# Conditioned transformer layer with attention, a shared expert and top-two routed experts

A Trainium2 kernel in Tile, and a series of changes to it. Each change is traced through the code, then its result is given.

The kernel computes modulation rows, an attention part and a second normalisation for 16 token tiles of 128 rows, then a shared expert and two routed experts per token. Every normalised token row is scattered into hbuf by expert, and block_table turns the expert counts into a table of 128-row blocks, each with an expert number (tbl row 0) and a start row (tbl row 1), and puts their total in nblk. A software pipeline loads a block's rows and weights at offsets held in SP registers, runs gate, up and down products on the PE through PSUM, and stores the result to ybuf; the first NB0 = 32 blocks run always, the others under runtime conditions on the total. At the end gather fetches two rows per token from ybuf through yrows and they are weighted and added to the residual. Tile slots (three per weight tag in wpool, two per tag in rpool) and the semaphores that Tile derives from reads and writes order the engines.

## The inputs

The reference program's inputs, by name, type and shape:

~~~text
L0_attn_X: float32 [2, 1024, 512]
L0_attn_W_in: float32 [512, 1536]
L0_attn_b_in: float32 [1536]
L0_attn_W_out: float32 [512, 512]
L0_attn_b_out: float32 [512]
L0_attn_gamma: float32 [512]
L0_attn_beta: float32 [512]
L0_ffn_gate_w: float32 [512, 8]
L0_ffn_w_gate: float32 [8, 512, 352]
L0_ffn_w_up: float32 [8, 512, 352]
L0_ffn_w_down: float32 [8, 352, 512]
L0_ffn_sw_gate: float32 [512, 704]
L0_ffn_sw_up: float32 [512, 704]
L0_ffn_sw_down: float32 [704, 512]
L0_c: float32 [2, 512]
L0_wmod: float32 [512, 3072]
~~~

## The kernel

This version passes the check below. Parts that the changes do not touch are left out, as marked.

~~~python
from contextlib import ExitStack
import concourse.bass as bass
import concourse.tile as tile
from concourse import mybir
from concourse.masks import make_identity
from concourse._compat import with_exitstack
FP = mybir.dt.float32
I32 = mybir.dt.int32
U32 = mybir.dt.uint32
AF = mybir.ActivationFunctionType
ALU = mybir.AluOpType
AX = mybir.AxisListType
PSUM = bass.MemoryType.PSUM
DRAM = bass.MemoryType.DRAM
SP = mybir.EngineType.SP
P = 128
EPS = 1e-5
HALF = 0.5
@with_exitstack
def kernel_body(
    ctx: ExitStack,
    tc: tile.TileContext,
    x: bass.AP,
    w_in: bass.AP,
    b_in: bass.AP,
    w_out: bass.AP,
    b_out: bass.AP,
    cols: bass.AP,
    gate_w: bass.AP,
    w_gate: bass.AP,
    w_up: bass.AP,
    w_down: bass.AP,
    sw_gate: bass.AP,
    sw_up: bass.AP,
    sw_down: bass.AP,
    c_t: bass.AP,
    wmod: bass.AP,
    rope: bass.AP,
    out: bass.AP,
):
    nc = tc.nc
    B, S, D = x.shape
    E, _, H = w_gate.shape
    KC = D // P
    NJ = S // P
    NT = B * NJ
    NS = NT // 4
    SPB = NS // B
    TOK = NT * P
    HS = sw_gate.shape[1]
    NF = HS // P
    HP = P // 2
    if HS != NF * P + HP or KC * H != 2 * HS or NF != 5:
        raise ValueError("the shared expert is laid out for five chunks and a half")
    ROT = D // 2
    HCH = [(h0, min(P, H - h0)) for h0 in range(0, H, P)]
    NH = len(HCH)
    FULL = H // P
    TOPK = 2
    R = TOK + P
    NB = (TOPK * TOK + E * (P - 1)) // P
    NB0 = TOPK * TOK // P
    xf = x.rearrange("b s d -> (b s) d").rearrange("(g j p) d -> g p j d", j=4, p=P)
    of = out.rearrange("b s d -> (b s) d").rearrange("(t p) d -> t p d", p=P)
    wi = w_in.rearrange("(k p) n -> p k n", p=P)
    wm = wmod.rearrange("(k p) n -> p k n", p=P)
    const = ctx.enter_context(tc.tile_pool(name="const", bufs=1))
    xpool = ctx.enter_context(tc.tile_pool(name="xpool", bufs=3))
    act = ctx.enter_context(tc.tile_pool(name="act", bufs=1))
    gtp = ctx.enter_context(tc.tile_pool(name="gtp", bufs=1))
    small = ctx.enter_context(tc.tile_pool(name="small", bufs=3))
    psums = ExitStack()
    ps_mm = psums.enter_context(tc.tile_pool(name="ps_mm", bufs=3, space=PSUM))
    ps_tr = psums.enter_context(tc.tile_pool(name="ps_tr", bufs=2, space=PSUM))
    ps_sh = psums.enter_context(tc.tile_pool(name="ps_sh", bufs=3, space=PSUM))
    dram = ctx.enter_context(tc.tile_pool(name="dram", bufs=1, space=DRAM))
    hbuf = dram.tile([E * R + P, D], FP, name="hbuf")
    hlin = dram.tile([NT, P, D], FP, name="hlin")
    ybuf = dram.tile([NB * P, D], FP, name="ybuf")
    xres = dram.tile([4, P, D], FP, name="xres")
    mods = dram.tile([6, B, D], FP, name="mods")
    def mm_ps(name):
        return ps_mm.tile([P, 512], FP, tag="mm", name=name)
    def tr_ps(name):
        return ps_tr.tile([P, 512], FP, tag="tr", name=name)
    def sh_ps(name):
        return ps_sh.tile([P, 512], FP, tag="sh", name=name)
    def act_tile(home, name):
        return act.tile([P, KC, 512], FP, tag=f"act{home}", name=name)
    ident = const.tile([P, P], FP, name="ident")
    make_identity(nc, ident)
    eps_t = const.tile([P, 1], FP, name="eps_t")
    nc.gpsimd.memset(eps_t, EPS)
    ones_t = const.tile([P, P], FP, name="ones_t")
    nc.gpsimd.memset(ones_t, 1.0)
    before_t = const.tile([P, P], FP, name="before_t")
# ... lines 97 to 105 left out
    def ramp(shape, pattern, name, base=0, channel=0):
        t = const.tile(shape, FP, name=name)
        nc.gpsimd.iota(
            t,
            pattern=pattern,
            base=base,
            channel_multiplier=channel,
            allow_small_or_imprecise_dtypes=True,
        )
        return t
    ex_no = ramp([P, E], [[1, E]], "ex_no")
    ex_row = ramp([P, E], [[R, E]], "ex_row")
    ex_end = ramp([P, E], [[R, E]], "ex_end", channel=1)
    rows_b = ramp([P, TOK // P], [[P, TOK // P]], "rows_b")
    blk_no = ramp([1, NB], [[1, NB]], "blk_no")
    blk_row = ramp([1, NB], [[P, NB]], "blk_row")
    upto = const.tile([P, E, E], FP, name="upto")
    nc.gpsimd.memset(upto, 0.0)
    for e in range(E):
        nc.gpsimd.memset(upto[:, e, 0 : e + 1], 1.0)
    csb = const.tile([P, KC, B], FP, name="csb")
    nc.sync.dma_start(csb, c_t)
    colsb = const.tile([P, 3, KC], FP, name="colsb")
    nc.sync.dma_start(colsb, cols)
    def load_mod(m, home):
        t = act_tile(home, f"wmod{m}")
        nc.sync.dma_start(t, wm[:, :, m * D : (m + 1) * D])
        return t
    xs = [None] * NS
    def load_x(g):
        t = xpool.tile([P, 4, D], FP, tag="x", name=f"x{g}")
        xs[g] = t
        for j0, j1 in ((0, 1), (1, 4)) if g == 0 else ((0, 4),):
            nc.sync.dma_start(t[:, j0:j1], xf[g][:, j0:j1])
            yield
    attn = ExitStack()
    late = attn.enter_context(tc.tile_pool(name="late", bufs=1, side="right"))
    ln = attn.enter_context(tc.tile_pool(name="ln", bufs=2, side="right"))
    early = ExitStack()
    epool = early.enter_context(tc.tile_pool(name="early", bufs=1))
    kvp = early.enter_context(tc.tile_pool(name="kvp", bufs=2))
# ... lines 147 to 151 left out
    w_kv = epool.tile([P, 2, KC, D], FP, name="w_kv")
    for i in range(2):
        nc.sync.dma_start(w_kv[:, i], wi[:, :, (i + 1) * D : (i + 2) * D])
    b_kv = epool.tile([P, 2 * D], FP, name="b_kv")
    nc.sync.dma_start(b_kv, b_in[D : 3 * D].partition_broadcast(P))
    R2 = ROT // 2
    cs = epool.tile([P, NJ, 2, R2], FP, name="cs")
# ... lines 159 to 163 left out
    w_o = late.tile([P, KC, D], FP, name="w_o")
# ... lines 165 to 168 left out
    b_o = late.tile([P, D], FP, name="b_o")
    nc.sync.dma_start(b_o, b_out.partition_broadcast(P))
    gw = const.tile([P, KC, E], FP, name="gw")
    nc.sync.dma_start(gw, gate_w.rearrange("(k p) e -> p k e", p=P))
    wm_gb = load_mod(5, 0)
    sig_c = const.tile([P, KC, B], FP, name="sig_c")
    nc.scalar.activation(sig_c, csb, AF.Sigmoid)
    CT = P // KC
    sc_pad = late.tile([P, KC, CT], FP, name="sc_pad")
    nc.gpsimd.memset(sc_pad, 0.0)
    nc.vector.tensor_mul(sc_pad[:, :, 0:B], csb, sig_c)
    pick = late.tile([P, B], FP, name="pick")
# ... lines 181 to 184 left out
    def mod_parts(m, w, t):
        ps = mm_ps(f"mod_{m}")
        for k in range(KC):
            nc.tensor.matmul(
                ps[k * CT : (k + 1) * CT, :],
                sc_pad[:, k, :],
                w[:, k, :],
                start=True,
                stop=True,
                tile_position=(0, k * CT),
            )
        nc.scalar.copy(t, ps)
    def mod_sum(m, w):
        ps = mm_ps(f"modsum_{m}")
        nc.tensor.matmul(ps[:B, :], pick, w[:, 0, :], start=True, stop=True)
        return ps[:B, :]
    def mod_add(m, w, plus):
        t = w[:B, 1, :]
        nc.vector.tensor_scalar(t, mod_sum(m, w), plus, None, ALU.add)
        nc.sync.dma_start(mods[m], t)
        return t
    def mod_gate(m, w):
        ps = mod_sum(m, w)
        t, mag = w[:B, 1, :], w[:B, 2, :]
        nc.vector.tensor_scalar(t, ps, 0.0, 2.0, ALU.is_ge, ALU.mult)
        nc.scalar.activation(mag, ps, AF.Abs)
        nc.vector.tensor_scalar(mag, mag, 0.25, None, ALU.max)
        nc.vector.scalar_tensor_tensor(t, t, 1.0, mag, ALU.subtract, ALU.mult)
        nc.sync.dma_start(mods[m], t)
    def spread(m, b, pool, tag, bufs):
        t = pool.tile([P, D], FP, tag=tag, bufs=bufs, name=f"{tag}_{b}")
        nc.sync.dma_start(t, mods[m, b].partition_broadcast(P))
        return t
    def own_parts(m, w):
        t = kvp.tile([P, D + 2 * R2], FP, tag="pr", name=f"parts_{m}")[:, 0:D]
        mod_parts(m, w, t)
        return t
    def spread_now(t, b, plus, tag):
        ps = mm_ps(f"{tag}_{b}")
        nc.tensor.matmul(
            ps, pick[:, b : b + 1].to_broadcast([P, P]), t, start=True, stop=True
        )
        row = late.tile([P, D], FP, tag=tag, bufs=B, name=f"{tag}_{b}")
        nc.scalar.activation(row, ps, AF.Identity, bias=plus)
        return row
    modT = late.tile([P, 2, KC, B], FP, name="modT")
    def turn_mod(i, raw):
        ps = tr_ps(f"modT_{i}")
        for f in range(KC):
            nc.tensor.transpose(
                ps[:, f * B : (f + 1) * B], raw[:, f * P : (f + 1) * P], ident[0:B, 0:B]
            )
        nc.vector.tensor_copy(modT[:, i].rearrange("p f b -> p (f b)"), ps[:, 0 : KC * B])
    ca1, sa, ga, cb1, sb, gb, cg, sg = ([None] * B for _ in range(8))
    zero_t = const.tile([P, 1], FP, name="zero_t")
    nc.gpsimd.memset(zero_t, 0.0)
# ... lines 241 to 249 left out
    )
    nc.vector.tensor_scalar(cs[:, :, 1, :], cs[:, :, 1, :], 1.0, None, ALU.add)
    mv1 = const.tile([P, NT, 2], FP, name="mv1")
    rs1 = const.tile([P, NT], FP, name="rs1")
    def moments(mv, rs, src, name):
        st = small.tile([P, 6], FP, tag="st", name=f"st_{name}")
        nc.vector.bn_stats(st, src)
        nc.vector.bn_aggr(mv, st)
        sd = small.tile([P, 1], FP, tag="sd", name=f"sd_{name}")
        nc.scalar.activation(sd, mv[:, 1:2], AF.Sqrt, bias=eps_t)
        nc.vector.reciprocal(rs, sd)
    def normalize(dst, src, name):
        mv = small.tile([P, 2], FP, tag="mv", name=f"mv_{name}")
        rs = small.tile([P, 1], FP, tag="rs", name=f"rs_{name}")
        moments(mv, rs, src, name)
        off = small.tile([P, 1], FP, tag="off", name=f"off_{name}")
        nc.vector.tensor_scalar(off, mv[:, 0:1], -1.0, rs, ALU.mult, ALU.mult)
        nc.scalar.activation(dst, src, AF.Identity, bias=off, scale=rs)
    def transposes(src, name):
        ps = tr_ps(f"tr_{name}")
        for f in range(KC):
            nc.tensor.transpose(
                ps[:, f * P : (f + 1) * P], src[:, f * P : (f + 1) * P], ident
            )
        return ps
    xnT = [None] * NS
    XNT_HOME = [1, 2, 5, 3]
    HT_HOME = [0, 1, 0, 5]
    if NS != 4 or B != 2:
        raise ValueError("the homes are laid out for two sequences of two groups")
    hn_of = {}
    def norm1(t):
        g, j, b = t // 4, t % 4, t // NJ
        if xs[g] is None:
            next(load_x(g))
        xt = xs[g][:, j, :]
        moments(mv1[:, t, :], rs1[:, t : t + 1], xt, f"a{t}")
        h = ln.tile([P, D], FP, tag="h", name=f"h_{t}")
# ... lines 288 to 291 left out
        hn = ln.tile([P, D], FP, tag="hn", name=f"hn_{t}")
        normalize(hn, h, f"b{t}")
        hn_of[t] = hn
    def turn1(t):
        g, j = t // 4, t % 4
        hn = hn_of.pop(t)
        if j == 0:
            xnT[g] = act_tile(XNT_HOME[g], f"xnT_{g}")
# ... lines 300 to 309 left out
    def kv_half(t, i):
        g, j = t // 4, t % 4
        if i == 0:
            fronts[t] = kvp.tile([P, 2, D], FP, tag="kv", name=f"kv_{t}")
# ... lines 314 to 323 left out
    def kv_back(t, acc):
        kv = fronts.pop(t)
        ss = small.tile([P, 2], FP, tag="ss", name=f"ss_{t}")
        sq = kvp.tile([P, D], FP, tag="sq", bufs=1, name=f"sq_{t}")
        for i in range(2):
            nc.scalar.activation(sq, kv[:, i, :], AF.Square, accum_out=ss[:, i : i + 1])
        pr = kvp.tile([P, D + 2 * R2], FP, tag="pr", name=f"pr_{t}")
# ... lines 331 to 333 left out
        cross = kvp.tile([P, 2, R2], FP, tag="cross", bufs=1, name=f"cross_{t}")
        both = kvp.tile([P, 2, R2], FP, tag="both", bufs=1, name=f"dsum_{t}")
# ... lines 336 to 342 left out
        inv = small.tile([P, 2], FP, tag="inv", name=f"inv_{t}")
        nrm = small.tile([P, 2], FP, tag="nrm", name=f"nrm_{t}")
        nc.scalar.activation(nrm, ss, AF.Sqrt)
        nc.vector.reciprocal(inv, nrm)
        w = small.tile([P, 1], FP, tag="w", name=f"w_{t}")
        nc.vector.tensor_mul(w, inv[:, 0:1], inv[:, 1:2])
        if t % NJ == 0:
            nc.vector.tensor_scalar(acc, pr, w, None, ALU.mult)
        else:
            nc.vector.scalar_tensor_tensor(acc, pr, w, acc, ALU.mult, ALU.add)
    def mix(b, acc):
        pair = acc[:, 0:ROT].rearrange("p (i two) -> p i two", two=2)
        half = kvp.tile([P, 2, R2], FP, tag="cross", bufs=1, name=f"half_{b}")
# ... lines 356 to 368 left out
        aT = small.tile([P, KC], FP, tag="aT", name=f"aT_{b}")
        RC = ROT // P
# ... lines 371 to 377 left out
    wqT = late.tile([P, KC, D], FP, name="wqT")
    def turn_wq():
        for f in range(KC):
            ps = tr_ps(f"wqT_{f}")
            for k in range(KC):
                nc.tensor.transpose(
                    ps[:, k * P : (k + 1) * P], w_q[:, k, f * P : (f + 1) * P], ident
                )
            nc.scalar.copy(wqT[:, f, :], ps)
    def one_matrix(b, aT):
        aw = act_tile((3, 2)[b], f"aw_{b}")
        for k in range(KC):
            if k % 2:
                nc.scalar.activation(
                    aw[:, k, :], w_o[:, k, :], AF.Copy, scale=aT[:, k : k + 1]
                )
            else:
                nc.vector.tensor_scalar(
                    aw[:, k, :], w_o[:, k, :], aT[:, k : k + 1], None, ALU.mult
                )
        wp = act_tile(4, f"wp_{b}")
# ... lines 399 to 421 left out
    def project(t, wp):
        g, j, b = t // 4, t % 4, t // NJ
        xt = xs[g][:, j, :]
        u = ln.tile([P, D], FP, tag="u", bufs=1, name=f"u_{t}")
# ... lines 426 to 440 left out
        if g == 0:
            nc.sync.dma_start(xres[t], xt)
    hT = [None] * NS
    hr = [None] * NT
    hrow = None
    def norm2(t):
        xh = hrow.tile([P, D], FP, tag="hr", name=f"hr_{t}")
        normalize(xh, xs[t // 4][:, t % 4, :], f"c{t}")
        hr[t] = xh
# ... lines 450 to 467 left out
    wts = const.tile([P, NT, TOPK], FP, name="wts")
    picks = const.tile([P, NT, TOPK, E], FP, name="picks")
    rowf = const.tile([P, NT, TOPK], FP, name="rowf")
    rows = const.tile([P, NT, TOPK], I32, name="rows")
    yrows = const.tile([P, NT, TOPK], I32, name="yrows")
    seen = const.tile([P, NT + 1, E], FP, name="seen")
    nc.gpsimd.memset(seen[:, 0, :], 0.0)
    def scatter(idx, src):
        ins = nc.gpsimd.indirect_dma_start(
            out=hbuf,
            out_offset=bass.IndirectOffsetOnAxis(ap=idx, axis=0),
            in_=src,
            in_offset=None,
            bounds_check=E * R + P - 1,
            oob_is_err=True,
        )
        tc.declare_no_dep(ins.ins, group="rows", reason="each row has one writer")
        tc.add_to_no_dep_group("rows", ins.ins)
    def route(g):
# ... lines 487 to 497 left out
        lg = small.tile([P, 4, E], FP, tag="lg", name=f"lgs_{g}")
        nc.vector.tensor_copy(lg.rearrange("p j e -> p (j e)"), ps[:, 0 : 4 * E])
        mx = small.tile([P, 4], FP, tag="mx", name=f"mx_{g}")
        nc.vector.tensor_reduce(mx, lg, AX.X, ALU.max)
        nc.vector.tensor_sub(lg, lg, mx.unsqueeze(2).to_broadcast([P, 4, E]))
        ex = small.tile([P, 4, E], FP, tag="ex", name=f"ex_{g}")
        nc.scalar.activation(ex, lg, AF.Exp)
        sm = small.tile([P, 4], FP, tag="sm", name=f"sm_{g}")
        nc.vector.tensor_reduce(sm, ex, AX.X, ALU.add)
        nc.vector.reciprocal(sm, sm)
        p = small.tile([P, 4, E], FP, tag="p", name=f"p_{g}")
        nc.vector.tensor_mul(p, ex, sm.unsqueeze(2).to_broadcast([P, 4, E]))
        top = small.tile([P, 4, 8], FP, tag="top", name=f"top_{g}")
        place = small.tile([P, 4, 8], U32, tag="place", name=f"place_{g}")
        for j in range(4):
            nc.vector.max(top[:, j, :], p[:, j, :])
            nc.vector.max_index(place[:, j, :], top[:, j, :], p[:, j, :])
        nc.vector.tensor_copy(wts[:, t0 : t0 + 4, :], top[:, :, 0:TOPK])
        no = small.tile([P, 4, TOPK], FP, tag="no", name=f"no_{g}")
        nc.vector.tensor_copy(no, place[:, :, 0:TOPK])
        pick = picks[:, t0 : t0 + 4]
        for s in range(TOPK):
            nc.vector.tensor_tensor(
                pick[:, :, s, :],
# ... lines 522 to 525 left out
        both = small.tile([P, 4, E], FP, tag="both", name=f"both_{g}")
# ... lines 527 to 530 left out
    def place_rows(g, both):
# ... lines 532 to 543 left out
        rk = small.tile([P, 4, E], FP, tag="rk", name=f"rk_{g}")
        nc.vector.tensor_tensor(
            rk,
            ps[:, 0 : 4 * E].rearrange("p (j e) -> p j e", e=E),
            ex_row.unsqueeze(1).to_broadcast([P, 4, E]),
            ALU.add,
        )
        at = small.tile([P, 4, TOPK, E], FP, tag="at", name=f"at_{g}")
        for s in range(TOPK):
            nc.vector.tensor_mul(at[:, :, s, :], picks[:, t0 : t0 + 4, s, :], rk)
        nc.vector.tensor_reduce(rowf[:, t0 : t0 + 4, :], at, AX.X, ALU.add)
        nc.vector.tensor_copy(rows[:, t0 : t0 + 4, :], rowf[:, t0 : t0 + 4, :])
        for j in range(4):
            src = hr[t0 + j]
            if g < NS - 1:
                src = hrow.tile([P, D], FP, tag="again", bufs=1, name=f"again_{t0 + j}")
                nc.sync.dma_start(src, hlin[t0 + j])
            for s in range(TOPK):
                scatter(rows[:, t0 + j, s : s + 1], src)
    tbl = const.tile([1, 2, NB], I32, name="tbl")
    nblk = const.tile([1, 1], I32, name="nblk")
    def block_table():
        zeros_t = hrow.tile([P, D], FP, tag="hr", name="zeros_t")
        nc.gpsimd.memset(zeros_t, 0.0)
        nc.sync.dma_start(hbuf[E * R : E * R + P, :], zeros_t)
        for i in range(NB0, NB):
            nc.sync.dma_start(ybuf[i * P : (i + 1) * P, :], zeros_t)
        ps = tr_ps("count")
        nc.tensor.matmul(ps[:, 0:E], ones_t, seen[:, NT, :], start=True, stop=True)
        cnt = table.tile([P, E], FP, name="cnt")
        nc.vector.tensor_copy(cnt, ps[:, 0:E])
        end = table.tile([P, E], FP, name="end")
        nc.vector.tensor_add(end, cnt, ex_end)
        endi = table.tile([P, E], I32, name="endi")
        nc.vector.tensor_copy(endi, end)
        for e in range(E):
            scatter(endi[:, e : e + 1], zeros_t)
        M = TOK // P
        more = table.tile([P, E, M], FP, name="more")
        nc.vector.tensor_tensor(
            more,
            cnt.unsqueeze(2).to_broadcast([P, E, M]),
            rows_b.unsqueeze(1).to_broadcast([P, E, M]),
            ALU.is_gt,
        )
        nball = table.tile([P, E], FP, name="nball")
        nc.vector.tensor_reduce(nball, more, AX.X, ALU.add)
        cu = table.tile([P, E, E], FP, name="cu")
        nc.vector.tensor_mul(cu, upto, nball.unsqueeze(1).to_broadcast([P, E, E]))
        cumall = table.tile([P, E], FP, name="cumall")
        nc.vector.tensor_reduce(cumall, cu, AX.X, ALU.add)
        nb, cum = nball[0:1, :], cumall[0:1, :]
        past = table.tile([1, NB, E], FP, name="past")
        nc.vector.tensor_tensor(
            past,
            blk_no.unsqueeze(2).to_broadcast([1, NB, E]),
            cum.unsqueeze(1).to_broadcast([1, NB, E]),
            ALU.is_ge,
        )
        be = table.tile([1, NB], FP, name="be")
        nc.vector.tensor_reduce(be, past, AX.X, ALU.add)
        nc.vector.tensor_mul(past, past, nb.unsqueeze(1).to_broadcast([1, NB, E]))
        st = table.tile([1, NB], FP, name="st")
        nc.vector.tensor_reduce(st, past, AX.X, ALU.add)
        nc.vector.scalar_tensor_tensor(st, st, -float(P), blk_row, ALU.mult, ALU.add)
        nc.vector.scalar_tensor_tensor(st, be, float(R), st, ALU.mult, ALU.add)
        nc.vector.tensor_scalar(st, st, float(E * R), None, ALU.min)
        nc.vector.tensor_scalar(be, be, float(E - 1), None, ALU.min)
        nc.vector.tensor_copy(tbl[:, 0, :], be)
        nc.vector.tensor_copy(tbl[:, 1, :], st)
        nc.vector.tensor_copy(nblk, cum[:, E - 1 : E])
        lead = table.tile([P, E], FP, name="lead")
        nc.vector.tensor_sub(lead, cumall, nball)
        nc.vector.scalar_tensor_tensor(lead, lead, float(P), ex_row, ALU.mult, ALU.subtract)
        pk = picks.rearrange("p t s e -> p (t s) e")
        nc.vector.tensor_mul(pk, pk, lead.unsqueeze(1).to_broadcast([P, NT * TOPK, E]))
        shift = table.tile([P, NT * TOPK], FP, name="shift")
        nc.vector.tensor_reduce(shift, pk, AX.X, ALU.add)
        rf = rowf.rearrange("p t s -> p (t s)")
        nc.vector.tensor_add(rf, rf, shift)
        nc.vector.tensor_copy(yrows.rearrange("p t s -> p (t s)"), rf)
    gTs = {}
    def gate_full(dst, sg, pg, pu):
        nc.scalar.activation(sg, pg, AF.Sigmoid)
        nc.vector.tensor_mul(sg, sg, pg)
        nc.vector.tensor_mul(dst, sg, pu)
    def gate_half(gT, sg, ps):
        nc.scalar.activation(sg[:HP, :], ps[:HP, :], AF.Sigmoid)
        nc.vector.tensor_mul(sg[:HP, :], sg[:HP, :], ps[:HP, :])
        by_tile = [
            v.rearrange("p (j two q) -> p j two q", two=2, q=P)
            for v in (gT[:, NF, :], sg, ps)
        ]
        for odd in range(2):
            dst, a, u = (v[:, :, odd, :] for v in by_tile)
            nc.vector.tensor_mul(
                dst[odd * HP : (odd + 1) * HP], a[:HP], u[HP:]
            )
    def shared_chunk(n, g, wt):
        if n == 0:
            gTs[g] = gtp.tile([P, NF + 1, 512], FP, tag="gT", name=f"gT_{g}")
# ... lines 645 to 652 left out
        sgm = unit.tile([P, 512], FP, tag="sg", bufs=2, name=f"sg_{n}_{g}")
        if n < NF:
            gate_full(gTs[g][:, n, :], sgm, *pss)
        else:
            gate_half(gTs[g], sgm, pss[0])
    def chunk_weights(n):
        def fetch(w, c0, src, h0, m):
            nc.sync.dma_start(
                w[:, :, c0 : c0 + m],
                src[:, h0 : h0 + m].rearrange("(k p) h -> p k h", p=P),
            )
        a = unit.tile([P, KC, P], FP, tag="wg", bufs=2, name=f"cg_{n}")
# ... lines 665 to 668 left out
        u = unit.tile([P, KC, P], FP, tag="wu", bufs=2, name=f"cu_{n}")
# ... lines 670 to 672 left out
    def before_mix(b):
        ga[b] = spread(2, b, late, "ga", 1)
        cb1[b] = spread(4, b, late, "cb1", 1)
        sb[b] = spread(3, b, late, "sb", 1)
        cg[b], sg[b] = ca1[b], sa[b]
        nc.gpsimd.tensor_mul(cg[b], ca1[b], ga[b])
        nc.gpsimd.tensor_add(sg[b], b_o, sa[b])
    def start_acc(b):
        return kvp.tile([P, D + 2 * R2], FP, tag="acc", bufs=1, name=f"acc_{b}")
    def second_rows():
        ca1[1] = spread_now(parts_ca, 1, ones_t[:, 0:1], "ca1")
        sa[1] = spread_now(parts_sa, 1, zero_t, "sa")
    def own(m, w):
        mod_parts(m, w, w[:, 0, :])
    raws = {}
    def add(m, w, plus):
        raws[m] = mod_add(m, w, plus)
# ... lines 690 to 719 left out
    unit = units.enter_context(tc.tile_pool(name="unit", bufs=2, side="right"))
    hroom = ExitStack()
    hrow = hroom.enter_context(tc.tile_pool(name="hrow0", bufs=4, side="right"))
    wts_c = {0: chunk_weights(0), 1: chunk_weights(1)}
    both = {}
    def chunk(n):
        shared_chunk(n, 0, wts_c.pop(n))
        if n + 2 < NF + 1:
            wts_c[n + 2] = chunk_weights(n + 2)
    def logits(g):
        both[g] = route(g)
    def ranks(g):
        place_rows(g, both.pop(g))
    acc = start_acc(1)
    T = NJ
# ... lines 735 to 781 left out
    gbp = ctx.enter_context(tc.tile_pool(name="gbp", bufs=1, reuse_waits="tile"))
    gb = [spread(5, b, gbp, f"gb{b}", 1) for b in range(B)]
    wpool = ctx.enter_context(tc.tile_pool(name="wpool", bufs=3, reuse_waits="tile"))
    wp = one_matrix(1, aT)
    hroom = ExitStack()
    hrow = hroom.enter_context(
        tc.tile_pool(name="hrow1", bufs=4, side="right", reuse_waits="tile")
# ... lines 789 to 800 left out
    ranks(NS - 1)
    table = hroom.enter_context(
        tc.tile_pool(name="table", bufs=1, side="right", reuse_waits="tile")
    )
    block_table()
    hroom.close()
    attn.close()
    psums.close()
    ps_mm = ctx.enter_context(tc.tile_pool(name="ps_mm2", bufs=5, space=PSUM))
    ps_tr = ctx.enter_context(tc.tile_pool(name="ps_tr2", bufs=3, space=PSUM))
    gpool = ctx.enter_context(tc.tile_pool(name="gpool", bufs=1, side="right", reuse_waits="tile"))
    rpool = ctx.enter_context(tc.tile_pool(name="rpool", bufs=2, side="right", reuse_waits="tile"))
    def weight_tiles(name):
        return (
            wpool.tile([P, KC, H], FP, tag="wg", name=f"wg_{name}"),
            wpool.tile([P, KC, H], FP, tag="wu", name=f"wu_{name}"),
            wpool.tile([P, NH, D], FP, tag="wd", name=f"wd_{name}"),
        )
    def load_weights(tiles, srcs):
        wg, wu, wd = tiles
        nc.sync.dma_start(wg, srcs[0].rearrange("(k p) h -> p k h", p=P))
        nc.sync.dma_start(wu, srcs[1].rearrange("(k p) h -> p k h", p=P))
        nc.sync.dma_start(
            wd[:, 0:FULL, :], srcs[2][0 : FULL * P, :].rearrange("(k p) d -> p k d", p=P)
        )
        if H % P:
            nc.sync.dma_start(wd[: H % P, FULL, :], srcs[2][FULL * P : H, :])
    def shared_weights(again):
        wgu, wds = [], []
        KH = KC // 2
        for i in range(2):
            wg, wu, wd = weight_tiles(f"s{i}{again}")
            views = []
            for w, src in ((wg, sw_gate), (wu, sw_up)):
                v = w.rearrange("p k h -> p (k h)").rearrange("p (k h) -> p k h", k=KH)
                nc.sync.dma_start(
                    v, src.rearrange("(k p) h -> p k h", p=P)[:, i * KH : (i + 1) * KH, :]
                )
                views.append(v)
            wgu.append(views)
            n = 3 if i == 0 else NF - 3
            nc.sync.dma_start(
                wd[:, 0:n, :],
                sw_down[i * 3 * P : (i * 3 + n) * P, :].rearrange("(k p) d -> p k d", p=P),
            )
            wds += [wd[:, c, :] for c in range(n)]
        for half in range(2):
            nc.sync.dma_start(wd[half * HP : (half + 1) * HP, 2, :], sw_down[NF * P :, :])
        wds.append(wd[:, 2, :])
        def up_part(which, k, h0, m):
            return wgu[k // KH][which][:, k % KH, h0 : h0 + m]
        return up_part, wds
    def gated(dst, m, pg, pu, name, n):
        sg = gpool.tile([P, 512], FP, tag="sg", bufs=8, name=f"sg_{name}")
        nc.scalar.activation(sg[:m, :n], pg[:m, :n], AF.Sigmoid)
        nc.vector.tensor_mul(sg[:m, :n], sg[:m, :n], pg[:m, :n])
        nc.vector.tensor_mul(dst, sg[:m, :n], pu[:m, :n])
    def shared_up(g, up_part, between=None):
        pool = gtp if g % 2 == 0 else gpool
        gT = pool.tile([P, NF + 1, 512], FP, tag="gT", name=f"gT_{g}")
        for n in range(NF + 1):
            if n < NF:
                pss = mm_ps(f"pg_{n}_{g}"), mm_ps(f"pu_{n}_{g}")
                for i, ps in enumerate(pss):
                    for k in range(KC):
                        nc.tensor.matmul(
                            ps,
                            up_part(i, k, n * P, P),
                            hT[g][:, k, :],
                            start=(k == 0),
                            stop=(k == KC - 1),
                        )
            else:
                ps = mm_ps(f"ph_{g}")
                for k in range(KC):
                    for i in range(2):
                        nc.tensor.matmul(
                            ps[i * HP : (i + 1) * HP, :],
                            up_part(i, k, n * P, HP),
                            hT[g][:, k, :],
                            start=(k == 0),
                            stop=(k == KC - 1),
                            tile_position=(0, i * HP),
                        )
            sg = gpool.tile([P, 512], FP, tag="sg", bufs=8, name=f"sg_{n}_{g}")
            if n < NF:
                gate_full(gT[:, n, :], sg, *pss)
            else:
                gate_half(gT, sg, ps)
            if between:
                between()
        return gT
    def shared_down(g, gT, wds, use, apart=False):
        for j0 in range(0, 4, 2):
            pss = [tr_ps(f"sd_{g}_{j0 + i}") for i in range(2)]
            def chunk(i, c):
                rows = slice(i * HP, (i + 1) * HP) if c == NF else slice(0, P)
                nc.tensor.matmul(
                    pss[i],
                    gT[rows, c, (j0 + i) * P : (j0 + i + 1) * P],
                    wds[c][rows, :],
                    start=(c == 0),
                    stop=(c == NF),
                )
            if apart and j0 == 2:
                for i in range(2):
                    for c in range(NF + 1):
                        chunk(i, c)
            else:
                for i in range(2):
                    for c in range(NF):
                        chunk(i, c)
                for i in range(2):
                    chunk(i, NF)
            for i in range(2):
                use(g * 4 + j0 + i, pss[i])
    def keep_shared(t, ps):
        z = xs[t // 4][:, t % 4, :]
        a = spare[:, t % 4, :]
        nc.vector.tensor_mul(a, ps, gb[t // NJ])
        nc.gpsimd.tensor_add(z, z, a)
    def gather(t):
        ys = []
        for s in range(TOPK):
            y = gpool.tile([P, D], FP, tag="sg", bufs=8, name=f"y{s}_{t}")
            nc.gpsimd.indirect_dma_start(
                out=y,
                out_offset=None,
                in_=ybuf,
                in_offset=bass.IndirectOffsetOnAxis(ap=yrows[:, t, s : s + 1], axis=0),
                bounds_check=NB * P - 1,
                oob_is_err=True,
            )
            ys.append(y)
        return ys
    def add_routed(t):
        y0, y1 = gather(t)
        z = xs[t // 4][:, t % 4, :]
        nc.scalar.activation(y0, y0, AF.Copy, scale=wts[:, t, 0:1])
        nc.vector.scalar_tensor_tensor(y0, y1, wts[:, t, 1:2], y0, ALU.mult, ALU.add)
        nc.vector.tensor_mul(y0, y0, gb[t // NJ])
        nc.vector.tensor_add(z, z, y0)
    def add_shared(t, ps):
        a = spare[:, t % 4, :]
        nc.vector.tensor_mul(a, ps, gb[t // NJ])
        nc.vector.tensor_add(a, a, xs[t // 4][:, t % 4, :])
        nc.sync.dma_start(of[t], a)
    first = range(0, NS // 2)
    last = range(NS // 2, NS)
    spare = act_tile(4, "spare")
    xs[0] = act_tile(2, "x0_again")
    nc.sync.dma_start(xs[0], xres.rearrange("j p d -> p j d"))
    up_part, wds = shared_weights("a")
    for g in first:
        gT = gTs[0] if g == 0 else shared_up(g, up_part)
        shared_down(g, gT, wds, keep_shared)
    def block_rows(i):
        r = nc.values_load(
            tbl[0:1, 1, i : i + 1],
            engines=[SP],
            min_val=0,
            max_val=E * R,
            skip_runtime_bounds_check_because="the table holds a row of a block",
        )
        hb = rpool.tile([P, D], FP, tag="hb", name=f"hb_{i}")
        nc.sync.dma_start(hb, hbuf[bass.ds(r, P), :])
        return hb
    def block_weights(i, count=None):
        e = nc.values_load(
            tbl[0:1, 0, i : i + 1],
            engines=[SP],
            min_val=0,
            max_val=E - 1,
            skip_runtime_bounds_check_because="the table holds the number of an expert",
        )
        w = weight_tiles(f"r{i}")
        def load():
            load_weights(
                w,
                (
                    w_gate[bass.ds(e, 1)].rearrange("o d h -> (o d) h"),
                    w_up[bass.ds(e, 1)].rearrange("o d h -> (o d) h"),
                    w_down[bass.ds(e, 1)].rearrange("o h d -> (o h) d"),
                ),
            )
        if count is None:
            load()
        else:
            with tc.If(count > i):
                load()
        return w
    def block_in(i, hb):
        ps = transposes(hb, f"b{i}")
        hbT = rpool.tile([P, KC, P], FP, tag="hbT", name=f"hbT_{i}")
        nc.scalar.copy(hbT.rearrange("p k q -> p (k q)"), ps)
        return hbT
    def block_hidden(i, hbT, w):
        pg = mm_ps(f"bg_{i}")
        pu = mm_ps(f"bu_{i}")
        for ps, wt in ((pg, w[0]), (pu, w[1])):
            for k in range(KC):
                nc.tensor.matmul(
                    ps[:, :H], hbT[:, k, :], wt[:, k, :], start=(k == 0), stop=(k == KC - 1)
                )
        gt = rpool.tile([P, H], FP, tag="gt", name=f"gt_{i}")
        gated(gt, P, pg, pu, f"b{i}", H)
        return gt
    def block_turn(i, gt):
        ps = tr_ps(f"gtr_{i}")
        for c, (h0, m) in enumerate(HCH):
            nc.tensor.transpose(ps[:m, c * P : (c + 1) * P], gt[:, h0 : h0 + m], ident)
        gtT = rpool.tile([P, NH, P], FP, tag="gtT", name=f"gtT_{i}")
        if FULL:
            nc.vector.tensor_copy(
                gtT[:, 0:FULL, :].rearrange("p c q -> p (c q)"), ps[:, 0 : FULL * P]
            )
        if H % P:
            m = H % P
            nc.vector.tensor_copy(gtT[:m, FULL, :], ps[:m, FULL * P : NH * P])
        return gtT
    def block_out(i, gtT, w):
        ps = mm_ps(f"by_{i}")
        for c, (_, m) in enumerate(HCH):
            nc.tensor.matmul(
                ps, gtT[:m, c, :], w[2][:m, c, :], start=(c == 0), stop=(c == NH - 1)
            )
        y = rpool.tile([P, D], FP, tag="y", name=f"y_{i}")
        nc.scalar.copy(y, ps)
        nc.sync.dma_start(ybuf[i * P : (i + 1) * P, :], y)
    def count_on(engines):
        return nc.values_load(
            nblk[0:1, 0:1],
            engines=engines,
            min_val=NB0,
            max_val=NB,
            skip_runtime_bounds_check_because="the table counts the blocks",
        )
    EN = mybir.EngineType
    blocks = count_on([EN.PE, EN.Activation, EN.DVE, EN.SP])
    blocks_sp = count_on([EN.SP])
    hbs = {i: block_rows(i) for i in range(2)}
    weights = {i: block_weights(i) for i in range(2)}
    hbT = {0: block_in(0, hbs.pop(0))}
    turned = {}
    def finish_block(i):
        block_out(i, turned[i], weights[i])
    def block(i):
        if i + 2 < NB:
            hbs[i + 2] = block_rows(i + 2)
        if i + 2 < NB0:
            weights[i + 2] = block_weights(i + 2)
        gt = block_hidden(i, hbT.pop(i), weights[i])
        if i + 1 < NB:
            hbT[i + 1] = block_in(i + 1, hbs.pop(i + 1))
        if i > 0:
            finish_block(i - 1)
        turned[i] = block_turn(i, gt)
    for i in range(NB0):
        block(i)
        if NB0 <= i + 2 < NB:
            weights[i + 2] = block_weights(i + 2, blocks_sp)
    for i in range(NB0, NB + 1):
        if i < NB:
            with tc.If(blocks > i):
                block(i)
        with tc.If(blocks == i):
            finish_block(i - 1)
        if i + 2 < NB:
            weights[i + 2] = block_weights(i + 2, blocks_sp)
    up_part, wds = shared_weights("b")
    sums = list(range(NT))
    def next_sum():
        if sums:
            t = sums.pop(0)
            add_routed(t)
            if t < 4 * len(first):
                nc.sync.dma_start(of[t], xs[t // 4][:, t % 4, :])
    def finish(t, ps):
        add_shared(t, ps)
        next_sum()
    mids = {g: shared_up(g, up_part, next_sum) for g in last}
    for g in last:
        shared_down(g, mids[g], wds, finish, apart=(g == NS - 1))
_OUT = ((2, 1024, 512), 'float32')
def _rope(seq, rot, theta=10000.0):
    import numpy as _np
    f = _np.arange(0, rot, 2, dtype=_np.float32) / _np.float32(rot)
    inv = (_np.float32(1.0) / _np.float32(theta) ** f).astype(_np.float32)
    a = _np.arange(seq, dtype=_np.float32)[:, None] * inv[None, :]
    return _np.ascontiguousarray(_np.stack([_np.cos(a), _np.sin(a)], axis=1).astype(_np.float32))
def kernel(**inputs):
    import numpy as _np
    import concourse.bacc as _bacc
    import concourse.tile as _tile
    from concourse import mybir as _mybir
    from concourse.bass_utils import run_bass_kernel_spmd as _run
    a = {n: _np.asarray(v) for n, v in inputs.items()}
    def by_partition(v):
        return v.reshape(-1, 128).T
    D = a['L0_attn_X'].shape[2]
    arrays = {
# ... lines 1102 to 1114 left out
        'gate_w': a['L0_ffn_gate_w'],
        'w_gate': a['L0_ffn_w_gate'],
        'w_up': a['L0_ffn_w_up'],
        'w_down': a['L0_ffn_w_down'],
        'sw_gate': a['L0_ffn_sw_gate'],
        'sw_up': a['L0_ffn_sw_up'],
# ... lines 1121 to 1127 left out
    args = [
        nc.dram_tensor(n, v.shape, _mybir.dt.from_np(v.dtype), kind="ExternalInput").ap()
# ... lines 1130 to 1132 left out
    args.append(
        nc.dram_tensor("out_0_dram", shape, _mybir.dt.from_np(_np.dtype(dtype)), kind="ExternalOutput").ap()
    )
    with _tile.TileContext(nc) as tc:
        kernel_body(tc, *args)
    r = _run(nc, [arrays], core_ids=[0])
    return r.results[0]["out_0_dram"]
~~~

## The check

Each version is built for the chip and then run in the instruction-level simulator with its race detector on. The run must end, and the outputs must be finite and agree with the reference within bounds. A version can fail by a data race (a PSUM bank conflict among them), a semaphore race, a deadlock, NaN or inf, wrong values, a read of memory that it has not written, or a refusal by the build. The simulator fills memory that was never written with NaN and refuses most reads of bytes that still belong to an earlier tile. Tile gives a tile its slot at its first write; tiles of one tag take their slots in the order in which the code first writes them, while other ready work may be reordered; a deadlock over slots is found when the kernel is built.

## Change 1, to the kernel above

~~~diff
--- before.py
+++ after.py
@@ -566,8 +566,6 @@
         zeros_t = hrow.tile([P, D], FP, tag="hr", name="zeros_t")
         nc.gpsimd.memset(zeros_t, 0.0)
         nc.sync.dma_start(hbuf[E * R : E * R + P, :], zeros_t)
-        for i in range(NB0, NB):
-            nc.sync.dma_start(ybuf[i * P : (i + 1) * P, :], zeros_t)
         ps = tr_ps("count")
         nc.tensor.matmul(ps[:, 0:E], ones_t, seen[:, NT, :], start=True, stop=True)
         cnt = table.tile([P, E], FP, name="cnt")
~~~

The change removes the loop in block_table that stored zeros_t to the blocks of ybuf from NB0 to NB - 1. Two things are to be checked: whether every row of ybuf that gather fetches through yrows lies in a block that block_out has stored for every count in nblk, and whether the remaining uses of zeros_t still write all rows of hbuf that the blocks read as padding.

`lead` is `cumall` minus `nball`, the blocks of all experts before e, and becomes 128 * lead - e * R. Added to `rowf`, which holds e * R + r, it leaves yrows = 128 * lead + r. Ranks r count the earlier picks of the same expert, so they stay below cnt, where the zero rows begin. `nball` is the ceiling of cnt / 128, so r lies in block lead + r // 128, below the total c in `nblk`. The first loop stores blocks 0 to 30, each `block(i)` under `blocks > i` stores i - 1, and `blocks == i` at i = c stores c - 1. Every c from 32 to NB has blocks 0 to c - 1 stored, and gather fetches no other.

`zeros_t` is still scattered through `endi`: `ex_end` adds the partition number, so 128 rows from cnt on are zeroed per expert. A last block ends at row cnt + 126 or before it, inside them. For i at or past c, `st` is cut to E * R, the 128 rows of the remaining direct store. The deleted lines wrote only ybuf, so hbuf keeps every writer.

Verdict: it passes the check.

Result: the version passed the check.

## Change 2, on top of change 1

~~~diff
--- before.py
+++ after.py
@@ -59,7 +59,6 @@
     TOPK = 2
     R = TOK + P
     NB = (TOPK * TOK + E * (P - 1)) // P
-    NB0 = TOPK * TOK // P
     xf = x.rearrange("b s d -> (b s) d").rearrange("(g j p) d -> g p j d", j=4, p=P)
     of = out.rearrange("b s d -> (b s) d").rearrange("(t p) d -> t p d", p=P)
     wi = w_in.rearrange("(k p) n -> p k n", p=P)
@@ -1025,6 +1024,7 @@
         y = rpool.tile([P, D], FP, tag="y", name=f"y_{i}")
         nc.scalar.copy(y, ps)
         nc.sync.dma_start(ybuf[i * P : (i + 1) * P, :], y)
+    NB0 = TOPK * TOK // P
     def count_on(engines):
         return nc.values_load(
             nblk[0:1, 0:1],
@@ -1057,14 +1057,16 @@
         block(i)
         if NB0 <= i + 2 < NB:
             weights[i + 2] = block_weights(i + 2, blocks_sp)
-    for i in range(NB0, NB + 1):
+    def rest(i):
+        with tc.If(blocks == i):
+            finish_block(i - 1)
         if i < NB:
             with tc.If(blocks > i):
                 block(i)
-        with tc.If(blocks == i):
-            finish_block(i - 1)
-        if i + 2 < NB:
-            weights[i + 2] = block_weights(i + 2, blocks_sp)
+                if i + 2 < NB:
+                    weights[i + 2] = block_weights(i + 2, blocks_sp)
+                rest(i + 1)
+    rest(NB0)
     up_part, wds = shared_weights("b")
     sums = list(range(NT))
     def next_sum():
~~~

The change moves NB0 down to count_on and replaces the flat loop over the optional blocks by a recursive rest that nests each block's If inside the previous one. Two things are to be checked: whether each weight tile loaded in the nest gets a slot whose earlier readers all precede it, and whether every count from NB0 to NB runs finish_block exactly once per block.

`NB0` is 2 * 2048 / 128 = 32, and the main loop's last two trips load the weights of blocks 32 and 33. At `rest(NB0)` the three `wd` slots belong to blocks 31, 32 and 33, all written outside the nest. `finish_block(31)` stands in `block(32)`, under `blocks > 32`, and the reads for 32 and 33 stand in deeper calls of `rest`, under the same If. Behind `block(32)` that If also loads block 34, which exists from four experts on, since NB is 31 + E.

`wg` and `wu` of block 34 find the slots of block 31, last read in the main loop; `wd` finds none. An If is scheduled as a unit, and a tile from outside is released after all its accessors, so the three `wd` wait for the If to end. The If waits for the load, the load for a slot: a circle. `gtT` of block 33 meets the same wall, but deeper, in `rest(33)`.

At the second place, count c finishes 31 to c - 2 in `block` and c - 1 under `blocks == c`, once each.

Verdict: it deadlocks.

Result: the version deadlocked.

~~~text
DeadlockException: Deadlock detected!
Tile wd_r34_4462 (needed by I-4463, BassTileConditionalBlock from kernel.py::986) is waiting for a slot of tag 'wd' of pool 'wpool' (bufs=3); all of that tag's slots are held by wd_r31_4262, wd_r32_4349, wd_r33_4401.
If the tiles on a line above must be live at the same time, raise bufs= for their tag or give some of them another tag.
  line 1136, in kernel: with _tile.TileContext(nc) as tc:
~~~

## Change 3, on top of change 1

~~~diff
--- before.py
+++ after.py
@@ -59,7 +59,6 @@
     TOPK = 2
     R = TOK + P
     NB = (TOPK * TOK + E * (P - 1)) // P
-    NB0 = TOPK * TOK // P
     xf = x.rearrange("b s d -> (b s) d").rearrange("(g j p) d -> g p j d", j=4, p=P)
     of = out.rearrange("b s d -> (b s) d").rearrange("(t p) d -> t p d", p=P)
     wi = w_in.rearrange("(k p) n -> p k n", p=P)
@@ -952,7 +951,14 @@
     for g in first:
         gT = gTs[0] if g == 0 else shared_up(g, up_part)
         shared_down(g, gT, wds, keep_shared)
-    def block_rows(i):
+    def block_load(i, count=None):
+        e = nc.values_load(
+            tbl[0:1, 0, i : i + 1],
+            engines=[SP],
+            min_val=0,
+            max_val=E - 1,
+            skip_runtime_bounds_check_because="the table holds the number of an expert",
+        )
         r = nc.values_load(
             tbl[0:1, 1, i : i + 1],
             engines=[SP],
@@ -961,18 +967,9 @@
             skip_runtime_bounds_check_because="the table holds a row of a block",
         )
         hb = rpool.tile([P, D], FP, tag="hb", name=f"hb_{i}")
-        nc.sync.dma_start(hb, hbuf[bass.ds(r, P), :])
-        return hb
-    def block_weights(i, count=None):
-        e = nc.values_load(
-            tbl[0:1, 0, i : i + 1],
-            engines=[SP],
-            min_val=0,
-            max_val=E - 1,
-            skip_runtime_bounds_check_because="the table holds the number of an expert",
-        )
         w = weight_tiles(f"r{i}")
         def load():
+            nc.sync.dma_start(hb, hbuf[bass.ds(r, P), :])
             load_weights(
                 w,
                 (
@@ -986,7 +983,7 @@
         else:
             with tc.If(count > i):
                 load()
-        return w
+        return hb, w
     def block_in(i, hb):
         ps = transposes(hb, f"b{i}")
         hbT = rpool.tile([P, KC, P], FP, tag="hbT", name=f"hbT_{i}")
@@ -1025,6 +1022,7 @@
         y = rpool.tile([P, D], FP, tag="y", name=f"y_{i}")
         nc.scalar.copy(y, ps)
         nc.sync.dma_start(ybuf[i * P : (i + 1) * P, :], y)
+    NB0 = TOPK * TOK // P
     def count_on(engines):
         return nc.values_load(
             nblk[0:1, 0:1],
@@ -1034,37 +1032,41 @@
             skip_runtime_bounds_check_because="the table counts the blocks",
         )
     EN = mybir.EngineType
-    blocks = count_on([EN.PE, EN.Activation, EN.DVE, EN.SP])
+    blocks = count_on([EN.PE, EN.Activation, EN.DVE, EN.Pool, EN.SP])
     blocks_sp = count_on([EN.SP])
-    hbs = {i: block_rows(i) for i in range(2)}
-    weights = {i: block_weights(i) for i in range(2)}
-    hbT = {0: block_in(0, hbs.pop(0))}
+    loaded = {0: block_load(0), 1: block_load(1)}
+    hbT = {0: block_in(0, loaded[0][0])}
     turned = {}
-    def finish_block(i):
-        block_out(i, turned[i], weights[i])
+    def ahead(i):
+        if i < NB0:
+            loaded[i] = block_load(i)
+        elif i < NB:
+            loaded[i] = block_load(i, blocks_sp)
     def block(i):
-        if i + 2 < NB:
-            hbs[i + 2] = block_rows(i + 2)
         if i + 2 < NB0:
-            weights[i + 2] = block_weights(i + 2)
-        gt = block_hidden(i, hbT.pop(i), weights[i])
-        if i + 1 < NB:
-            hbT[i + 1] = block_in(i + 1, hbs.pop(i + 1))
+            ahead(i + 2)
+        gt = block_hidden(i, hbT.pop(i), loaded[i][1])
+        if i + 1 < NB0:
+            hbT[i + 1] = block_in(i + 1, loaded[i + 1][0])
         if i > 0:
-            finish_block(i - 1)
+            block_out(i - 1, turned.pop(i - 1), loaded.pop(i - 1)[1])
         turned[i] = block_turn(i, gt)
+        if i + 2 >= NB0:
+            ahead(i + 2)
     for i in range(NB0):
         block(i)
-        if NB0 <= i + 2 < NB:
-            weights[i + 2] = block_weights(i + 2, blocks_sp)
-    for i in range(NB0, NB + 1):
-        if i < NB:
-            with tc.If(blocks > i):
-                block(i)
-        with tc.If(blocks == i):
-            finish_block(i - 1)
-        if i + 2 < NB:
-            weights[i + 2] = block_weights(i + 2, blocks_sp)
+    def rest(i):
+        out_of, w_of = turned[i - 1], loaded[i - 1][1]
+        if i == NB:
+            block_out(i - 1, out_of, w_of)
+            return
+        with tc.If(blocks > i) as cmp:
+            hbT[i] = block_in(i, loaded[i][0])
+            block(i)
+            rest(i + 1)
+        with cmp.Else():
+            block_out(i - 1, out_of, w_of)
+    rest(NB0)
     up_part, wds = shared_weights("b")
     sums = list(range(NT))
     def next_sum():
~~~

The change moves NB0 down, merges row and weight loads into block_load, and nests the optional blocks as If and Else in a recursive rest. Two things are to be checked: whether tiles first written in the nested If get slots whose earlier tiles are released by then, counting block_out's reads in Else, and whether hb is loaded under blocks_sp on every path where block_in reads it.

`block(30)` and `block(31)` end with `ahead(32)` and `ahead(33)`, as `NB0` is 32. Since `if i + 1 < NB0` keeps `block(31)` from calling `block_in(32)`, both `hb` tiles stay unread and fill the two slots of `rpool`. They are read in `rest`: `block_in(32)` under `blocks > 32`, `block_in(33)` one If deeper. `block(32)`, under the outer If, ends with `ahead(34)`, which first writes `hb` of block 34 when NB = 31 + E exceeds 34.

The If is a unit for scheduling, and a tile written before it and read inside it is released only when it has ended. So the two slots wait for the outer If, that If waits for the load of block 34, and the load waits for a slot. The circle is closed. `wd` of block 34 would also find its three slots held by blocks 31 to 33, block 31 also by the Else; `load` writes `hb` before `load_weights`, so `hb` is met first.

The second place holds: `block_in(i)` runs under `blocks > i`, `hb` is loaded under `blocks_sp > i`, and both values come from `nblk`.

Verdict: it deadlocks.

Result: the version deadlocked.

~~~text
DeadlockException: Deadlock detected!
Tile hb_34_4444 (needed by I-4448, BassTileConditionalBlock from kernel.py::984) is waiting for a slot of tag 'hb' of pool 'rpool' (bufs=2); all of that tag's slots are held by hb_32_4346, hb_33_4391.
If the tiles on a line above must be live at the same time, raise bufs= for their tag or give some of them another tag.
  line 1136, in kernel: with _tile.TileContext(nc) as tc:
~~~

## Change 4, on top of change 1

~~~diff
--- before.py
+++ after.py
@@ -952,7 +952,14 @@
     for g in first:
         gT = gTs[0] if g == 0 else shared_up(g, up_part)
         shared_down(g, gT, wds, keep_shared)
-    def block_rows(i):
+    def block_load(i, count=None):
+        e = nc.values_load(
+            tbl[0:1, 0, i : i + 1],
+            engines=[SP],
+            min_val=0,
+            max_val=E - 1,
+            skip_runtime_bounds_check_because="the table holds the number of an expert",
+        )
         r = nc.values_load(
             tbl[0:1, 1, i : i + 1],
             engines=[SP],
@@ -961,18 +968,9 @@
             skip_runtime_bounds_check_because="the table holds a row of a block",
         )
         hb = rpool.tile([P, D], FP, tag="hb", name=f"hb_{i}")
-        nc.sync.dma_start(hb, hbuf[bass.ds(r, P), :])
-        return hb
-    def block_weights(i, count=None):
-        e = nc.values_load(
-            tbl[0:1, 0, i : i + 1],
-            engines=[SP],
-            min_val=0,
-            max_val=E - 1,
-            skip_runtime_bounds_check_because="the table holds the number of an expert",
-        )
         w = weight_tiles(f"r{i}")
         def load():
+            nc.sync.dma_start(hb, hbuf[bass.ds(r, P), :])
             load_weights(
                 w,
                 (
@@ -986,7 +984,7 @@
         else:
             with tc.If(count > i):
                 load()
-        return w
+        return hb, w
     def block_in(i, hb):
         ps = transposes(hb, f"b{i}")
         hbT = rpool.tile([P, KC, P], FP, tag="hbT", name=f"hbT_{i}")
@@ -1025,6 +1023,7 @@
         y = rpool.tile([P, D], FP, tag="y", name=f"y_{i}")
         nc.scalar.copy(y, ps)
         nc.sync.dma_start(ybuf[i * P : (i + 1) * P, :], y)
+    NB0 = TOPK * TOK // P
     def count_on(engines):
         return nc.values_load(
             nblk[0:1, 0:1],
@@ -1034,37 +1033,41 @@
             skip_runtime_bounds_check_because="the table counts the blocks",
         )
     EN = mybir.EngineType
-    blocks = count_on([EN.PE, EN.Activation, EN.DVE, EN.SP])
+    blocks = count_on([EN.PE, EN.Activation, EN.DVE, EN.Pool, EN.SP])
     blocks_sp = count_on([EN.SP])
-    hbs = {i: block_rows(i) for i in range(2)}
-    weights = {i: block_weights(i) for i in range(2)}
-    hbT = {0: block_in(0, hbs.pop(0))}
+    loaded = {0: block_load(0), 1: block_load(1)}
+    hbT = {0: block_in(0, loaded[0][0])}
     turned = {}
-    def finish_block(i):
-        block_out(i, turned[i], weights[i])
+    def ahead(i):
+        if i < NB0:
+            loaded[i] = block_load(i)
+        elif i < NB:
+            loaded[i] = block_load(i, blocks_sp)
     def block(i):
-        if i + 2 < NB:
-            hbs[i + 2] = block_rows(i + 2)
         if i + 2 < NB0:
-            weights[i + 2] = block_weights(i + 2)
-        gt = block_hidden(i, hbT.pop(i), weights[i])
-        if i + 1 < NB:
-            hbT[i + 1] = block_in(i + 1, hbs.pop(i + 1))
+            ahead(i + 2)
+        gt = block_hidden(i, hbT.pop(i), loaded[i][1])
+        if i + 1 < NB0:
+            hbT[i + 1] = block_in(i + 1, loaded[i + 1][0])
         if i > 0:
-            finish_block(i - 1)
+            block_out(i - 1, turned.pop(i - 1), loaded.pop(i - 1)[1])
         turned[i] = block_turn(i, gt)
+        if i + 2 >= NB0:
+            ahead(i + 2)
     for i in range(NB0):
         block(i)
-        if NB0 <= i + 2 < NB:
-            weights[i + 2] = block_weights(i + 2, blocks_sp)
-    for i in range(NB0, NB + 1):
-        if i < NB:
-            with tc.If(blocks > i):
-                block(i)
-        with tc.If(blocks == i):
-            finish_block(i - 1)
-        if i + 2 < NB:
-            weights[i + 2] = block_weights(i + 2, blocks_sp)
+    def rest(i):
+        out_of, w_of = turned[i - 1], loaded[i - 1][1]
+        if i == NB:
+            block_out(i - 1, out_of, w_of)
+            return
+        with tc.If(blocks > i) as cmp:
+            hbT[i] = block_in(i, loaded[i][0])
+            block(i)
+            rest(i + 1)
+        with cmp.Else():
+            block_out(i - 1, out_of, w_of)
+    rest(NB0)
     up_part, wds = shared_weights("b")
     sums = list(range(NT))
     def next_sum():
~~~

The change merges row and weight loads into block_load, assigns NB0 again, adds Pool to the engines of blocks, and nests the optional blocks as If and Else in rest. Two things are to be checked: whether every count stores each of its ybuf blocks with the right out_of and w_of, and whether wd and gtT slots needed in the nest are released, counting block_out's reads in Else.

`rest(i)` takes `turned[i - 1]` and `loaded[i - 1][1]` before `block(i)` pops them. A count c, from `NB0` = 32 to NB, stores blocks 31 to c - 2 in `block`, and c - 1 in the Else, or at `i == NB` directly. Each block is stored once with its own tiles.

`wd` of blocks 31, 32 and 33 are written before the nest and fill three slots; `block_out` reads them inside `blocks > 32`, block 31 in its Else too. None is released within that If, so `wd` of block 34 has no slot there; `gtT` of block 33 fails likewise, deeper.

An earlier write stops the build. `ahead(32)` and `ahead(33)` ran before the nest, and their `hb` tiles hold both slots of that tag. `block_in(32)` and `block_in(33)` stand inside the If for i = 32. With NB = 31 + E above 34, `block(32)` ends in `ahead(34)`, whose `load` writes `hb` ahead of `load_weights`. This write waits for a slot, both slots for the If's end, since the If is one scheduling unit, and the If for this write. The circle closes on `hb`.

Verdict: it deadlocks.

Result: the version deadlocked.

~~~text
DeadlockException: Deadlock detected!
Tile hb_34_4444 (needed by I-4448, BassTileConditionalBlock from kernel.py::985) is waiting for a slot of tag 'hb' of pool 'rpool' (bufs=2); all of that tag's slots are held by hb_32_4346, hb_33_4391.
If the tiles on a line above must be live at the same time, raise bufs= for their tag or give some of them another tag.
  line 1137, in kernel: with _tile.TileContext(nc) as tc:
~~~
